# A change to a kernel

A Trainium2 kernel in raw Bass. Each change is traced through the code before it is run; then its result is given, and at the end why.

## The inputs

From the reference program:

~~~python
kernel_name = 'mk_seq_preln_d1_jaxref_r8_09df77'
_drawn_inputs = setup_inputs
def setup_inputs(seed: int=0):
    np.random.seed(seed)
    _w = jnp.asarray
    def _L0_attn_setup():
        import jax, jax.numpy as jnp
        import numpy as np
        HIDDEN = 512
        HEADS = 32
        D_K = HIDDEN // HEADS
        key = jax.random.key(seed)
        ks = jax.random.split(key, 5)
        scale = 1.0 / np.sqrt(HIDDEN)
        x = jax.random.normal(ks[0], (2, 256, HIDDEN), dtype=jnp.float32)
        w_q = jax.random.uniform(ks[1], (HIDDEN, HIDDEN), jnp.float32, -scale, scale)
        w_k = jax.random.uniform(ks[2], (HIDDEN, HIDDEN), jnp.float32, -scale, scale)
        w_v = jax.random.uniform(ks[3], (HIDDEN, HIDDEN), jnp.float32, -scale, scale)
        w_o = jax.random.uniform(ks[4], (HIDDEN, HIDDEN), jnp.float32, -scale, scale)
        return {'x': x, 'w_q': w_q, 'w_k': w_k, 'w_v': w_v, 'w_o': w_o}
    _L0_attn_in = _L0_attn_setup()
    def _L0_ffn_setup():
        import jax, jax.numpy as jnp
        import numpy as np
        import math
        SQRT7 = math.sqrt(7.0)
        EPS = 1e-05
        def int4_quant(x):
            beta = jnp.mean(jnp.abs(x), axis=-1, keepdims=True)
            x_q = jnp.clip(jnp.round(x * SQRT7 / (beta + EPS)), -8, 7)
            return x_q * (beta * SQRT7) / SQRT7
        def int8_quant(x):
            gamma = jnp.max(jnp.abs(x), axis=-1, keepdims=True)
            x_q = jnp.clip(jnp.round(x * 127.0 / (gamma + EPS)), -128, 127)
            return x_q * gamma / 127.0
        def bitlinear(x, w, scale):
            w_mean = jnp.mean(jnp.abs(w))
            w_q = jnp.clip(jnp.round(w / (w_mean + EPS)), -1.0, 1.0)
            w_eff = w_q * w_mean * scale
            return jnp.einsum('...i,oi->...o', x, w_eff)
        key = jax.random.key(seed)
        ks = jax.random.split(key, 4)
        H, I = (512, 1376)
        B, S = (2, 256)
        x = jax.random.normal(ks[0], (B, S, H), dtype=jnp.float32)
        w_gate = jax.random.uniform(ks[1], (I, H), jnp.float32, -1.0, 1.0) / np.sqrt(H)
        w_up = jax.random.uniform(ks[2], (I, H), jnp.float32, -1.0, 1.0) / np.sqrt(H)
        w_down = jax.random.uniform(ks[3], (H, I), jnp.float32, -1.0, 1.0) / np.sqrt(I)
        ones = jnp.ones((1,), jnp.float32)
        return {'x': x, 'w_gate': w_gate, 'w_up': w_up, 'w_down': w_down, 's_gate': ones, 's_up': ones, 's_down': ones}
    _L0_ffn_in = _L0_ffn_setup()
    _d = {'L0_attn_x': _L0_attn_in['x'], 'L0_attn_w_q': _L0_attn_in['w_q'], 'L0_attn_w_k': _L0_attn_in['w_k'], 'L0_attn_w_v': _L0_attn_in['w_v'], 'L0_attn_w_o': _L0_attn_in['w_o'], 'L0_ffn_w_gate': _L0_ffn_in['w_gate'], 'L0_ffn_w_up': _L0_ffn_in['w_up'], 'L0_ffn_w_down': _L0_ffn_in['w_down'], 'L0_ffn_s_gate': _L0_ffn_in['s_gate'], 'L0_ffn_s_up': _L0_ffn_in['s_up'], 'L0_ffn_s_down': _L0_ffn_in['s_down']}
    _x0 = _d['L0_attn_x']
    _d['L0_attn_x'] = jax.random.normal(jax.random.fold_in(jax.random.key(seed), 1), (2, 1024, 512), dtype=_x0.dtype)
    del _x0
    return _d
def setup_inputs(seed=0):
    import zlib
    import numpy as np
    out = dict(_drawn_inputs(seed))
    spreads = {}
    factors = {}
    for name, (base, spread) in spreads.items():
        noise = np.random.default_rng([zlib.crc32(name.encode()), seed]).standard_normal(out[name].shape)
        drawn = base * np.exp(spread * noise) if base else spread * noise
        out[name] = jnp.asarray(drawn.astype(out[name].dtype))
    for name, factor in factors.items():
        out[name] = (out[name] * factor).astype(out[name].dtype)
    return out
~~~

## The kernel

This version passes the check below. Parts that the changes do not touch are left out, as marked.

~~~python
from contextlib import ExitStack
import numpy as np
import concourse.bass as bass
from concourse import mybir
ALU = mybir.AluOpType
ACT = mybir.ActivationFunctionType
AX = mybir.AxisListType
F32 = mybir.dt.float32
BF16 = mybir.dt.bfloat16
FP16 = mybir.dt.float16
I32 = mybir.dt.int32
P = 128
BATCH, SEQ, HID = 2, 1024, 512
HEADS, DK = 32, 16
INTER = 1376
LN_EPS = 1e-5
Q_EPS = 1e-5
SQRT7 = float(np.sqrt(7.0))
MAGIC = 12582912.0
TOK = BATCH * SEQ
TILES = TOK // P
BT = SEQ // P
KT = HID // P
SH = P // DK
SUPERS = BATCH * HEADS // SH
SPB = HEADS // SH
GH = 4
HALF = 512
KEYT = SEQ // P
STEPS = 4 * KEYT
EARLY_TRANSPOSES = {8: 8, 10: 12}
AHEAD = 16
SIDE = 64
PAIRS = SH // 2
ROWS = 3 * DK
AUG = ROWS + 2
AUX_HIGH, AUX_LOW = 32768.0, 8.0
HALF_RANGE = 32768.0
EXPONENT = 0x7F800000
IT = (INTER + P - 1) // P
ILAST = INTER - (IT - 1) * P
MEAN_BANK = (3, 3, 7)
JOBS = 4 * SUPERS
UNITS = 4 * SUPERS
# ... lines 45 to 51 stand in the diff
CHAIN = (1, 0, 2)
NORM_BANK = (7, 6, 3)
CH = INTER // 4
WCOL = KT * INTER
DCOL = IT * HID
def build(nc, x, wqT, wkT, wvT, woT, wgT, wuT, wdT, s_gate, s_up, s_down, out):
    ctx = ExitStack()
    with ctx:
        def sb(name, shape, dt):
            return ctx.enter_context(nc.sbuf_tensor(name, shape, dt))
        def sem(name):
            return ctx.enter_context(nc.semaphore(name))
        parts_d = nc.dram_tensor("parts_d", [SUPERS, 2, SH, 2, DK, SEQ], FP16, kind="Internal").ap()
        att_d = nc.dram_tensor("att_d", [BATCH, 2 * DK, SH, SPB, SEQ], F32, kind="Internal").ap()
        rden_d = nc.dram_tensor("rden_d", [BATCH, SH, SPB, SEQ], F32, kind="Internal").ap()
        XV = sb("XV", [P, 4, 4096], F32)
        QK = sb("QK", [P, 2, PAIRS, 2, SEQ], FP16)
        PB = sb("PB", [P, 3, GH, HALF], F32)
        spl = sb("spl", [P, 2, 3, HALF], FP16)
        qk32 = sb("qk32", [P, 2, HALF], F32)
        Vg = sb("Vg", [P, 2, KEYT, GH, 32], F32)
        wqk = sb("wqk", [P, 2, 2, KT, HID], FP16)
        wo = sb("wo", [P, KT, HID], F32)
        OS = sb("OS", [P, 2, HALF], F32)
        tg = sb("tg", [P, KT, INTER], BF16)
        tu = sb("tu", [P, KT, INTER], BF16)
        td = sb("td", [P, IT, HID], BF16)
        ident = sb("ident", [P, P], F32)
        identb = sb("identb", [P, P], BF16)
        identh = sb("identh", [P, P], FP16)
# ... lines 82 to 90 left out
        nmb = sb("nmb", [P, 4, 2, 2, 2], FP16)
        nmT = sb("nmT", [2 * GH, 2, HALF], FP16)
# ... lines 93 to 112 left out
        def xin(t):
            return XV[:, 3, t % 4 * HID:(t % 4 + 1) * HID] if 4 <= t < 8 else PB[:, 0, t % 4]
        xnr = PB[:, 1]
# ... lines 116 to 121 left out
        DQ = DCOL // 4
# ... lines 123 to 131 left out
        num = [XV[:, 1, :].rearrange("p (g t) -> p g t", g=SPB), XV[:, 2, :].rearrange("p (g t) -> p g t", g=SPB)]
        rdn = QK[:, :, :, :, :].rearrange("p s q h t -> p (s q h t)").bitcast(F32).rearrange(
            "p (b g t) -> p b g t", b=BATCH, g=SPB)
        den = qk32[:, :, 0:256]
        xh = XV[:, 0, 0:1024].rearrange("p (s n) -> p s n", s=2)
        att = XV[:, 0, 1024:2048].rearrange("p (s g t) -> p s g t", s=2, g=SPB)
        junk = XV[:, 0, 2048:2560]
        hin = XV[:, 3, 0:2 * INTER].rearrange("p (s n) -> p s n", s=2)
        rel = XV[:, 3, 2 * INTER:2 * INTER + 2 * CH].rearrange("p (s n) -> p s n", s=2)
        xr = PB[:, 0]
        outt = PB[:, 1, 0:2]
        vgb = Vg[:, :, :, :, :].rearrange("p s k h d -> p (s k h d)").bitcast(BF16)
        xq = vgb[:, 0:1024].rearrange("p (s n) -> p s n", s=2)
        xqT = vgb[:, 1024:2048].rearrange("p (s k t) -> p s k t", s=2, k=KT)
        qi = spl[:, :, :, :].rearrange("p s a n -> p (s a n)").bitcast(BF16)[:, 0:2 * INTER].rearrange("p (s n) -> p s n", s=2)
        qiT = PB[:, 2].rearrange("p h n -> p (h n)").bitcast(BF16)[:, 0:2 * IT * P].rearrange(
            "p (s k t) -> p s k t", s=2, k=IT)
        wraw = [t[:, :, :].rearrange("p k n -> p (k n)").bitcast(F32)[:, 0:KT * HID].rearrange("p (k n) -> p k n", k=KT)
                for t in (td, tu)] + [wo[:, :, :]]
        wv = PB[:, 2].rearrange("p h n -> p (h n)").bitcast(FP16).rearrange("p (a k n) -> p a k n", a=2, k=KT)
        wpart = [wqk[:, 0], wqk[:, 1], wv]
        xparts = [XV[:, b, :].bitcast(FP16).rearrange("p (a k t) -> p a k t", a=2, k=KT) for b in range(BATCH)]
        crow = OS[0:1, :, :].bitcast(FP16).rearrange("p r n -> p (r n)").rearrange("p (r n) -> p r n", r=2)
        ps = ctx.enter_context(nc.psum_tensor("ps", [P, 8, 512], F32))
        x_in = [sem(f"x_in{r}") for r in range(8)]
        s_in, wo_in = sem("s_in"), sem("wo_in")
        raw_in = [sem(f"raw_in{w}") for w in range(3)]
        consts, ident_ok, id_zero = sem("consts"), sem("ident_ok"), sem("id_zero")
        bn_step, stats, var_ok, rs_ready = sem("bn_step"), sem("stats"), sem("var_ok"), sem("rs_ready")
        xn_ready, xt_psum, xt_copy = sem("xn_ready"), sem("xt_psum"), sem("xt_copy")
        v_psum, v_copy = sem("v_psum"), sem("v_copy")
# ... lines 163 to 168 stand in the diff
        aux_set, aux_in = sem("aux_set"), sem("aux_in")
        wn_in, wn_sum, wn_psum, wn_tot = [sem(f"wn_in{w}") for w in range(3)], sem("wn_sum"), sem("wn_psum"), sem("wn_tot")
        wn_pow, wn_step, wn_scale, es_ready = sem("wn_pow"), sem("wn_step"), sem("wn_scale"), sem("es_ready")
        w_high, w_low, xl_ready, v_back = sem("w_high"), sem("w_low"), sem("xl_ready"), sem("v_back")
        vg_ready, vg_ones = sem("vg_ready"), sem("vg_ones")
        s_psum, s_used = sem("s_psum"), sem("s_used")
        nm_ready, nm_step, nm_parts = sem("nm_ready"), sem("nm_step"), sem("nm_parts")
        rows_psum, rows_used = sem("rows_psum"), sem("rows_used")
        nm_in = [sem(f"nm_in{r}") for r in range(2)]
        st_psum, probs, av_done = sem("st_psum"), sem("probs"), sem("av_done")
        os_copy, os_out = sem("os_copy"), [sem(f"os_out{r}") for r in range(2)]
        den_in = [sem(f"den_in{b}") for b in range(2)]
        num_in = [sem(f"num_in{b}") for b in range(2)]
        rdn_in = [sem(f"rdn_in{b}") for b in range(2)]
        den_rec, rden_out = sem("den_rec"), sem("rden_out")
        xr_in = [sem(f"xr_in{r}") for r in range(4)]
        att_ready, o_psum, x2_ready, f_stats = sem("att_ready"), sem("o_psum"), sem("x2_ready"), sem("f_stats")
        f_bn, f_var, f_rs, xh_ready, x_abs = sem("f_bn"), sem("f_var"), sem("f_rs"), sem("xh_ready"), sem("x_abs")
        q_step, xq_ready, xq_psum, xq_copy = sem("q_step"), sem("xq_ready"), sem("xq_psum"), sem("xq_copy")
        g_psum, u_psum, rel_ready, sq_ready = sem("g_psum"), sem("u_psum"), sem("rel_ready"), sem("sq_ready")
        h_ready, hm_step, hs_ready, y_ready, qi_ready = (sem("h_ready"), sem("hm_step"), sem("hs_ready"),
                                                         sem("y_ready"), sem("qi_ready"))
        qt_psum, qt_copy, d_psum, o_ready = sem("qt_psum"), sem("qt_copy"), sem("d_psum"), sem("o_ready")
        out_done = [sem(f"out_done{r}") for r in range(4)]
        scal_ok, down_zero, waits_carried = sem("scal_ok"), sem("down_zero"), sem("waits_carried")
        block = ctx.enter_context(nc.Block())
        def own_wait(eng, semaphore, value):
            eng.wait_ge(semaphore, value)
            eng.sem_inc(waits_carried, 1)
        def first(n, limit):
            return isinstance(n, int) and n < limit
        def step_items(step):
            found = []
            for j in range(4):
                n = (step + AHEAD) * 4 + j
                found.append((n // SUP_ITEMS, n % SUP_ITEMS // UNIT_ITEMS, n % UNIT_ITEMS))
            return found
# ... lines 206 to 214 stand in the diff
            return AV_BANK + (n + 1) % 2
        def job_in(unit):
            n = unit + JOBS_AHEAD
            return n if 0 <= unit and n < JOBS else None
        def tile_bank(t):
            return t % 4 if t < BT else 6 + t % 2
        def pe_tile_transpose(pe, t):
            pe.wait_ge(xn_ready, t + 1)
            back = 4 if t < BT else 2
            if t == BT:
                pe.wait_ge(job_copy, JOBS_AHEAD)
            elif t >= back:
                pe.wait_ge(xt_copy, t - back + 1)
                pe.wait_ge(xl_ready, t - back + 1)
            for k in range(KT):
                last = nc.tensor.transpose(ps[:, tile_bank(t), k * P:(k + 1) * P], xnr[:, t % 4, k * P:(k + 1) * P], ident[:])
            last.then_inc(xt_psum, 1)
        PRODUCTS = ((0, 0), (0, 1), (1, 0))
        def pe_tile_values(pe, t, k):
            if k == 0:
                if t == 0:
                    pe.wait_ge(w_low, 3)
                    pe.wait_ge(scal_ok, 1)
                if t in (0, 4, 8, 12):
                    pe.wait_ge(xt_copy, t + 4)
                    pe.wait_ge(xl_ready, t + 4)
                if t >= 2:
                    pe.wait_ge(v_copy, t - 1)
            for m, (a, b) in enumerate(PRODUCTS):
                last = nc.tensor.matmul(ps[:, 4 + t % 2, :], xparts[t // BT][:, a, k, t % BT * P:(t % BT + 1) * P],
                                        wv[:, b, k, :], start=(k == 0 and m == 0), stop=(k == KT - 1 and m == 2))
            if k == KT - 1:
                last.then_inc(v_psum, 1)
        def pe_mean(pe, w):
            pe.wait_ge(w_tot, w + 1)
            if w == 0:
                pe.wait_ge(wn_tot, 3)
            elif w == 1:
                pe.wait_ge(w_fac, 1)
            nc.tensor.matmul(ps[:, MEAN_BANK[w], 8 * w:8 * w + 1], ones[:], wtot[:, w:w + 1], start=True, stop=True)\
                .then_inc(w_psum, 1)
        def pe_norm(pe, w):
            pe.wait_ge(wn_sum, CHAIN.index(w) + 1)
            nc.tensor.matmul(ps[:, NORM_BANK[w], w:w + 1], ones[:], sqsum[:, w:w + 1], start=True, stop=True)\
                .then_inc(wn_psum, 1)
        def pe_job(pe, n, m):
            sup, qk, half = job_of(n)
# ... lines 262 to 268 stand in the diff
                    pe.wait_ge(xt_copy, 4 + 4 * half)
                    pe.wait_ge(xl_ready, 4 + 4 * half)
                    if n >= 2:
                        pe.wait_ge(job_copy, n - 1)
            group = sup % SPB
            last = nc.tensor.matmul(ps[:, job_bank(n), :], wqk[:, qk, a, k, group * P:(group + 1) * P],
# ... lines 275 to 280 stand in the diff
            set_, half = unit // 2, unit % 2
            at = item_at(sup, unit, k)
            if k == 0:
                if unit == 0:
                    pe.wait_ge(k_stack, sup * 64 + 64)
                if unit < 2:
                    pe.wait_ge(q_stack[half], sup * 64 + 64)
            if at < S_BANKS:
                pe.wait_ge(xt_copy, BT)
                pe.wait_ge(xl_ready, BT)
            else:
                pe.wait_ge(s_used, at - S_BANKS + 1)
            rows = slice(side * SIDE, side * SIDE + ROWS)
            nc.tensor.matmul(ps[:, at % S_BANKS, :],
                             QK[rows, sup % 2, 2 * set_ + p, 0, half * HALF + qt * P:half * HALF + (qt + 1) * P],
                             QK[rows, sup % 2, 2 * set_ + p, 1, kh * HALF:(kh + 1) * HALF],
                             start=True, stop=True).then_inc(s_psum, 1)
        def pe_max_rows(pe, unit):
            pe.wait_ge(nm_parts, unit + 1)
# ... lines 300 to 310 stand in the diff
            last.then_inc(rows_psum, 1)
# ... lines 312 to 318 stand in the diff
                if sup == 0 and unit == 0:
# ... lines 320 to 329 stand in the diff
        def pe_av(pe, sup, step):
            unit, kt = step // KEYT, step % KEYT
            set_, at = unit // 2, sup * 4 + unit
            pe.wait_ge(probs, sup * 4 * STEPS + (4 * step + 4))
# ... lines 334 to 347 stand in the diff
            def item(step, j):
                ahead, unit, k = step_items(step)[j]
                if not (last and ahead):
# ... lines 351 to 376 stand in the diff
            pe.wait_ge(att_ready, t + 1)
            if not first(t, 1):
                pe.wait_ge(x2_ready, t)
            for g in range(SPB):
                last = nc.tensor.matmul(ps[:, 0, :], att[:, r % 2, g, :], wo[:, g, :],
                                        start=(g == 0), stop=(g == SPB - 1))
            last.then_inc(o_psum, 1)
        def pe_xq_transpose(pe, t, r):
            pe.wait_ge(xq_ready, t + 1)
            if not first(t, 2):
                pe.wait_ge(qt_copy, (t - 1) * 2)
            dst = ps[:, 1, :].bitcast(BF16)
            for k in range(KT):
                last = nc.tensor.transpose(dst[:, k * P:(k + 1) * P], xq[:, r % 2, k * P:(k + 1) * P], identb[:])
            last.then_inc(xq_psum, 1)
        def pe_gate_up(pe, t, r):
            pe.wait_ge(xq_copy, t + 1)
            for c in range(4):
                n = t * 4 + c
                for w, bank, ready, used in ((tg, 2, g_psum, rel_ready), (tu, 4, u_psum, h_ready)):
                    if not first(n, 2):
                        pe.wait_ge(used, n - 1)
                    for k in range(KT):
                        last = nc.tensor.matmul(ps[:, bank + c % 2, 0:CH], xqT[:, r % 2, k, :],
                                                w[:, k, c * CH:(c + 1) * CH], start=(k == 0), stop=(k == KT - 1))
                    last.then_inc(ready, 1)
        def pe_inner_transpose(pe, t, r):
            pe.wait_ge(qi_ready, t + 1)
            if not first(t, 1):
                pe.wait_ge(qt_copy, t * 2)
            for k in range(IT):
                n = P if k < IT - 1 else ILAST
                dst = ps[:, 6, :].bitcast(BF16)[0:n, k * P:(k + 1) * P] if k < 8 else \
                    ps[:, 1, :].bitcast(BF16)[0:n, (k - 4) * P:(k - 3) * P]
                last = nc.tensor.transpose(dst, qi[:, r % 2, k * P:k * P + n], identb[:])
                if k in (7, IT - 1):
                    last.then_inc(qt_psum, 1)
        def pe_down(pe, t, r):
# ... lines 415 to 417 left out
            for k in range(IT):
                n = P if k < IT - 1 else ILAST
                last = nc.tensor.matmul(ps[:, 7, :], qiT[0:n, r % 2, k, :], td[0:n, k, :],
                                        start=(k == 0), stop=(k == IT - 1))
            last.then_inc(d_psum, 1)
        def positions(eng, one):
            def at(p, r):
                def tile(delta):
                    t = p + delta
                    return (t, (r + delta) % 4) if not isinstance(t, int) or 0 <= t < TILES else None
# ... lines 428 to 440 left out
        def _(pe):
# ... lines 442 to 451 left out
            for n in range(JOBS_AHEAD):
                for m in range(3 * KT):
                    pe_job(pe, n, m)
                if n == 0:
                    pe.wait_ge(xt_copy, BT)
                    pe.wait_ge(xl_ready, BT)
                    pe_norm(pe, 2)
                if n == 3:
                    pe.wait_ge(s_in, 48)
                    nc.tensor.matmul(ps[:, 4, 0:3], ones[0:1, :], srow[:], start=True, stop=True).then_inc(s_psum3, 1)
            pe_mean(pe, 0)
            pe.wait_ge(ident_ok, 3)
            item = 0
            def items(n):
                for k in range(item, item + n):
                    pe_scores(pe, 0, k // UNIT_ITEMS, k % UNIT_ITEMS)
                return item + n
            for t in range(TILES):
# ... lines 470 to 472 left out
                for k in range(KT):
                    pe_tile_values(pe, t, k)
                    item = items(1)
                    if item == 44:
                        pe_max_rows(pe, 0)
                if t == 4:
                    pe_mean(pe, 1)
            for sup in range(SUPERS):
                pe_superunit(pe, sup, sup == SUPERS - 1)
            pe.wait_ge(os_copy, UNITS)
            pe.wait_ge(s_used, SUP_ITEMS * SUPERS)
            pe.wait_ge(rows_used, UNITS)
            pe.wait_ge(wo_in, 64)
            for w in range(3):
                pe.wait_ge(w_tern[w], 4)
            pe.wait_ge(w_fac, 3)
            def one(tile):
                stage(tile, 0, lambda t, r: pe_gate_up(pe, t, r))
                stage(tile, -1, lambda t, r: pe_inner_transpose(pe, t, r))
                stage(tile, 2, lambda t, r: pe_attention_out(pe, t, r))
                stage(tile, 1, lambda t, r: pe_xq_transpose(pe, t, r))
                stage(tile, -1, lambda t, r: pe_down(pe, t, r))
            positions(pe, one)
        def act_tile_copy(act, t):
            b = t // BT
            if t == BT:
                act.wait_ge(w_tern[0], 4)
                act.wait_ge(w_tern[1], 4)
            act.wait_ge(xt_psum, t + 1)
            nc.scalar.activation(xparts[b][:, 0, :, t % BT * P:(t % BT + 1) * P],
                                 ps[:, tile_bank(t), :].rearrange("p (k t) -> p k t", k=KT), ACT.Copy, scale=X_SCALE)\
                .then_inc(xt_copy, 1)
        def act_value_copy(act, t):
            act.wait_ge(v_psum, t + 1)
            if t == 0:
                act.wait_ge(v_back, 1)
            if t == 4:
                act.wait_ge(w_tern[0], 1)
            nc.scalar.activation(XV[:, 3 - t // BT, t % BT * HID:(t % BT + 1) * HID], ps[:, 4 + t % 2, :], ACT.Copy,
                                 scale=vback[:, 1:2])\
                .then_inc(v_copy, 1)
        def act_job(act, n):
# ... lines 515 to 521 stand in the diff
            nc.scalar.activation(wpart[w][:, 0].bitcast(BF16), wraw[w], ACT.Square, accum_out=sqsum[:, w:w + 1])\
                .then_inc(wn_sum, 1)
        def act_weights(act, w, c, n):
            act.wait_ge(wn_scale, CHAIN.index(w) + 1)
            act.wait_ge(wn_sum, CHAIN.index(w) + 1)
            nc.scalar.activation(wpart[w][:, 0, :, c:c + n], wraw[w][:, :, c:c + n], ACT.Copy, scale=wscale[:, w:w + 1])\
                .then_inc(w_high, 1)
        def wsum_first(w, q):
            return q == (GATE_ORDER[0] if w == 0 else 0)
        def act_abs(act, w, q):
            if w == 1 and q == 0:
                act.wait_ge(w_low, 4)
            if wsum_first(w, q):
                act.wait_ge(raw_in[w], 16 * (4, 1, 5)[w])
                if w == 2:
                    act.wait_ge(down_zero, 1)
            nc.scalar.activation(ternq(w, q), raw(w, q), ACT.Abs, accum_out=wsum[:, w, q:q + 1]).then_inc(w_abs, 1)
        def act_round(act, w, q):
            if wsum_first(w, q):
                act.wait_ge(consts, 3)
                act.wait_ge(w_fac, w + 1)
            act.wait_ge(w_abs, 4 * w + 4)
            nc.scalar.activation(raw(w, q), raw(w, q), ACT.Identity, bias=magic[:], scale=wrec[:, w:w + 1])\
                .then_inc(w_round[w], 1)
        exp_reg = nc.scalar.alloc_register("exp_reg")
        def act_exp(act, sup, step, i):
            n = sup * 4 * STEPS + 4 * step + i
            at = sup * STEPS + step
# ... lines 550 to 565 stand in the diff
                at, r = sup * 4 + step // KEYT, step % KEYT
                if r == 2 and at + 1 < UNITS:
# ... lines 568 to 579 stand in the diff
                act_sums(act, UNITS - 1)
        def act_abs_x(act, t, r):
            act.wait_ge(xh_ready, t + 1)
            if not first(t, 2):
                act.wait_ge(xq_ready, t - 1)
            if not first(t, 1):
                act.wait_ge(x_abs, t)
            nc.scalar.activation(junk, xh[:, r % 2, :], ACT.Abs, accum_out=bsum[:, r % 2:r % 2 + 1]).then_inc(x_abs, 1)
        def act_xq_copy(act, t, r):
            act.wait_ge(xq_psum, t + 1)
            if not first(t, 2):
                act.wait_ge(u_psum, (t - 1) * 4)
            nc.scalar.activation(xqT[:, r % 2].rearrange("p k t -> p (k t)"), ps[:, 1, :].bitcast(BF16)[:, 0:HID],
                                 ACT.Copy).then_inc(xq_copy, 1)
        def act_gate(act, t, r):
            for c in range(4):
                n = t * 4 + c
                act.wait_ge(g_psum, n + 1)
                if not first(n, 2):
                    act.wait_ge(h_ready, n - 1)
                nc.scalar.activation(rel[:, c % 2, :], ps[:, 2 + c % 2, 0:CH], ACT.Relu,
                                     scale=agu[:, r % 2, 0:1]).then_inc(rel_ready, 1)
                act.wait_ge(rel_ready, n + 1)
                nc.scalar.activation(rel[:, c % 2, :], rel[:, c % 2, :], ACT.Square).then_inc(sq_ready, 1)
        def act_inner_round(act, t, r):
            act.wait_ge(hs_ready, t + 1)
            nc.scalar.activation(hin[:, r % 2, :], hin[:, r % 2, :], ACT.Identity, bias=magic[:],
                                 scale=hm[:, r % 2, 5:6]).then_inc(y_ready, 1)
        def act_inner_copy(act, t, r):
# ... lines 609 to 611 left out
            nc.scalar.activation(qiT[:, r % 2, 0:8, :].rearrange("p k t -> p (k t)"), ps[:, 6, :].bitcast(BF16),
                                 ACT.Copy).then_inc(qt_copy, 1)
            act.wait_ge(qt_psum, t * 2 + 2)
            src = ps[:, 1, :].bitcast(BF16)
            nc.scalar.activation(qiT[:, r % 2, 8:10, :].rearrange("p k t -> p (k t)"), src[:, 4 * P:6 * P], ACT.Copy)
            nc.scalar.activation(qiT[0:ILAST, r % 2, 10, :], src[0:ILAST, 6 * P:7 * P], ACT.Copy).then_inc(qt_copy, 1)
        @block.scalar
        def _(act):
# ... lines 620 to 632 left out
            act_job(act, 0)
            act_abs(act, 0, GATE_ORDER[0])
            act_job(act, 1)
            act_abs(act, 0, GATE_ORDER[1])
            act_job(act, 2)
            act_abs(act, 0, GATE_ORDER[2])
            act_weights(act, 2, 0, HID)
            act_job(act, 3)
            act_abs(act, 0, GATE_ORDER[3])
            act_job(act, 4)
            act_weights(act, 1, 256, 256)
            act_job(act, 5)
            act_round(act, 0, GATE_ORDER[0])
            act_round(act, 0, GATE_ORDER[1])
            for t in range(TILES):
# ... lines 648 to 706 left out
        def dve_factor(dve, w):
            dve.wait_ge(w_psum, w + 1)
            nc.vector.tensor_scalar(wmean[:, w:w + 1], ps[:, MEAN_BANK[w], 8 * w:8 * w + 1], 1.0 / (INTER * HID), None, ALU.mult)\
# ... lines 710 to 715 left out
            nc.vector.reciprocal(wrec[:, w:w + 1], wrec[:, w:w + 1]).then_inc(w_fac, 1)
        def dve_total_squares(dve, w):
            c = CHAIN.index(w)
            dve.wait_ge(wn_psum, c + 1)
            nc.vector.tensor_scalar(sqtot[:, w:w + 1], ps[:, NORM_BANK[w], w:w + 1], 1e-30, None, ALU.max).then_inc(wn_tot, 1)
# ... lines 721 to 742 left out
        def dve_weights(dve, w, c, n, order):
            dve.wait_ge(w_high, order)
            nc.vector.scalar_tensor_tensor(out=wpart[w][:, 1, :, c:c + n], in0=wraw[w][:, :, c:c + n], scalar=wscale[:, w:w + 1],
                                           in1=wpart[w][:, 0, :, c:c + n], op0=ALU.mult, op1=ALU.subtract).then_inc(w_low, 1)
        def dve_tile_rest(dve, t):
            dve.wait_ge(xt_copy, t + 1)
            high = xparts[t // BT][:, 0, :, t % BT * P:(t % BT + 1) * P]
            nc.vector.scalar_tensor_tensor(out=xparts[t // BT][:, 1, :, t % BT * P:(t % BT + 1) * P],
                                           in0=ps[:, tile_bank(t), :].rearrange("p (k t) -> p k t", k=KT), scalar=X_SCALE,
                                           in1=high, op0=ALU.mult, op1=ALU.subtract).then_inc(xl_ready, 1)
        def dve_round(dve, w, q):
            if q == 0:
                dve.wait_ge(w_fac, w + 1)
# ... lines 756 to 762 left out
        def dve_max(dve, sup, unit, k):
            qt, p, side, kh = item_of(k)
            idx = qt * 4 + side * 2 + p
# ... lines 766 to 770 left out
            nc.vector.tensor_reduce(mx[:, v % 2, idx, kh:kh + 1], ps[:, at % S_BANKS, :], AX.X, ALU.max).then_inc(s_used, 1)
            if k == UNIT_ITEMS - 1:
# ... lines 773 to 792 left out
        def dve_x2(dve, t, r):
            dve.wait_ge(o_psum, t + 1)
            dve.wait_ge(xr_in[r], xr_count(t, r))
            nc.vector.tensor_tensor(xr[:, r, :], ps[:, 0, :], xr[:, r, :], ALU.add).then_inc(x2_ready, 1)
# ... lines 797 to 827 left out
        def dve_inner(dve, t, r):
            for c in range(4):
# ... lines 830 to 834 left out
                nc.vector.tensor_tensor(hin[:, r % 2, c * CH:(c + 1) * CH], ps[:, 4 + c % 2, 0:CH], rel[:, c % 2, :],
# ... lines 836 to 861 left out
        def dve_out(dve, t, r):
# ... lines 863 to 865 left out
            nc.vector.scalar_tensor_tensor(out=outt[:, r % 2, :], in0=ps[:, 7, :], scalar=hm[:, r % 2, 6:7],
# ... lines 867 to 870 left out
        def _(dve):
# ... lines 872 to 906 left out
            nc.vector.tensor_copy(scal[:], ps[:, 4, 0:3]).then_inc(scal_ok, 1)
# ... lines 908 to 913 left out
            for k in range(4 * AHEAD):
                dve_max(dve, 0, k // UNIT_ITEMS, k % UNIT_ITEMS)
# ... lines 916 to 953 left out
        def pool_split_job(pool, n):
            s = n % 2
            own_wait(pool, job_copy, n + 1)
            if n >= 2:
                own_wait(pool, parts_out[s], 32 * (n // 2))
            cast(spl[:, s, 0, :], qk32[:, s, :]).then_inc(spl_step, 1)
            own_wait(pool, spl_step, n + 1)
            nc.gpsimd.tensor_tensor(spl[:, s, 1, :], qk32[:, s, :], spl[:, s, 0, :], ALU.subtract).then_inc(job_split, 1)
# ... lines 962 to 978 left out
        def pool_values(pool, sup, set_, batch, group):
# ... lines 980 to 984 left out
            src = src[:, :, bass.ds(group * P + set_ * 64, 64)].rearrange("p k (h d) -> p k h d", h=GH)
            nc.gpsimd.tensor_copy(Vg[:, set_, :, :, 0:DK], src).then_inc(vg_ready, 1)
        def pool_superunit(pool, sup, batch, group, nbatch, ngroup, last):
            for step in range(0, STEPS, KEYT):
                at = sup * 4 + step // KEYT
                if at + 1 < UNITS:
                    pool_split_max(pool, (at + 1) // 4, (at + 1) % 4)
                if job_in(at - 1):
                    pool_split_job(pool, job_in(at - 1))
                if step == 0:
                    own_wait(pool, av_done, sup * STEPS)
                    pool_values(pool, sup, 1, batch, group)
# ... lines 997 to 1003 left out
        def pool_att(pool, t, r):
# ... lines 1005 to 1007 left out
            else:
                b, at = t // 8, (t % 8) * P
                flat = XV[:, 1:3, :].rearrange("p a n -> p (a n)")
                a = flat[:, bass.ds(b * 4096, 4096)].rearrange("p (g t) -> p g t", g=SPB)[:, :, bass.ds(at, P)]
                flat = rdn.rearrange("p b g t -> p (b g t)")
                d = flat[:, bass.ds(b * 4096, 4096)].rearrange("p (g t) -> p g t", g=SPB)[:, :, bass.ds(at, P)]
# ... lines 1014 to 1030 left out
        def _(pool):
# ... lines 1032 to 1053 left out
            g.memset(Vg[:, :, :, :, :], 1.0).then_inc(vg_ones, 1)
# ... lines 1055 to 1065 left out
            for job in range(1, JOBS_AHEAD):
# ... lines 1067 to 1074 left out
            own_wait(pool, v_copy, TILES)
            for sup in range(SUPERS):
                pool_superunit(pool, sup, sup // SPB, sup % SPB, (sup + 1) // SPB, (sup + 1) % SPB, sup == SUPERS - 1)
# ... lines 1078 to 1081 left out
        def sp_parts_out(sp, n):
            sup, qk, half = job_of(n)
            sp.wait_ge(job_split, n + 1)
            for part in range(2):
                dst = parts_d[sup, qk, :, part, :, half * HALF:(half + 1) * HALF]
                sp.dma_start(dst, spl[:, n % 2, part, :]).then_inc(parts_out[n % 2], 16)
        def sp_stack(sp, sup, qk, start, n, landed):
            heads = parts_d[sup, qk].rearrange("(p s) a d t -> s (a d) p t", s=2)
            for side in range(2):
                at = side * SIDE
                high, both = heads[side, 0:DK, :, start:start + n], heads[side, :, :, start:start + n]
                for first_row, src in ((0, high), (DK, both)) if qk == 0 else ((0, both), (2 * DK, high)):
                    rows = src.shape[0]
                    sp.dma_start(QK[at + first_row:at + first_row + rows, sup % 2, :, qk, start:start + n], src)\
# ... lines 1096 to 1102 left out
        def sp_stack_q(sp, sup, half):
            sp.wait_ge(parts_out[half], sup * 64 + 64)
            sp_stack(sp, sup, 0, half * HALF, HALF, q_stack[half])
        def sp_aux_rows(sp, buf):
            sp.wait_ge(aux_set, 2)
            for side in range(2):
                for r in range(2):
                    row = side * SIDE + ROWS + r
                    sp.dma_start(QK[row:row + 1, buf, :, 1, :],
                                 crow[:, r, :].unsqueeze(1).broadcast_to([1, PAIRS, SEQ])).then_inc(aux_in, 16)
        def sp_max_rows(sp, at):
            sup, unit = at // 4, at % 4
            set_, half = unit // 2, unit % 2
            sp.wait_ge(rows_used, at + 1)
            for side in range(2):
                row = side * SIDE + ROWS
                sp.dma_start(QK[row:row + 2, sup % 2, 2 * set_:2 * set_ + 2, 0, half * HALF:(half + 1) * HALF],
                             nmT[side * GH:(side + 1) * GH, at % 2, :]).then_inc(nm_in[half], 16)
        def sp_sums_out(sp, at):
            unit, batch, group = at % 4, at // 4 // SPB, at // 4 % SPB
            gl, half = unit // 2, unit % 2
            dst = att_d[batch, :, gl * GH:(gl + 1) * GH, group, half * HALF:(half + 1) * HALF]
            sp.wait_ge(os_copy, at + 1)
            sp.dma_start(dst.rearrange("x h t -> h x t"), OS[:, at % 2, :]).then_inc(os_out[at % 2], 16)
        def sp_superunit(sp, sup, last):
            for unit in range(4):
                at = sup * 4 + unit
                n = job_in(at - 1)
# ... lines 1131 to 1134 left out
                if at + 1 < UNITS:
# ... lines 1136 to 1148 left out
            if last:
                sp_sums_out(sp, UNITS - 1)
# ... lines 1151 to 1156 left out
        def sp_rdn_in(sp, b):
            sp.wait_ge(rden_out, 16 * b + 16)
            for g in range(SPB):
# ... lines 1160 to 1163 left out
        def sp_tail_loads(sp):
# ... lines 1165 to 1167 left out
            for g in range(SPB):
                sp.dma_start(wo[:, g, :], woT[g * P:(g + 1) * P, :].rearrange("(h d) n -> d h n", d=DK)).then_inc(wo_in, 16)
            for r in range(2):
                sp.wait_ge(os_out[r], 32 * SPB + 16)
            sp_den_in(sp, 0)
        def sp_down_loads(sp):
            w = wdT[0:(IT - 1) * P, :].rearrange("(k p) n -> p k n", p=P)
            half = 2 * DQ
            for s, c0 in ((0, 0), (3, half)):
                k0, off = c0 // HID, c0 % HID
                dst, src_k, c = XV[:, s, 0:half], k0, 0
                if off:
                    sp.dma_start(dst[:, 0:HID - off], w[:, k0, off:HID]).then_inc(raw_in[2], 16)
                    c, src_k = HID - off, k0 + 1
                n = min((half - c) // HID, IT - 1 - src_k)
                sp.dma_start(dst[:, c:c + n * HID].rearrange("p (k n) -> p k n", n=HID), w[:, src_k:src_k + n, :])\
                    .then_inc(raw_in[2], 16)
                c, src_k = c + n * HID, src_k + n
                if src_k < IT - 1:
                    sp.dma_start(dst[:, c:half], w[:, src_k, 0:half - c]).then_inc(raw_in[2], 16)
                else:
                    sp.dma_start(dst[0:ILAST, c:half], wdT[(IT - 1) * P:, :]).then_inc(raw_in[2], 16)
        @block.sync
        def _(sp):
# ... lines 1192 to 1212 left out
            sp.dma_start(raw_u.rearrange("p (k n) -> p k n", k=KT), wuT.rearrange("(k p) n -> p k n", p=P))\
# ... lines 1214 to 1257 left out
            for r in range(4):
                sp.wait_ge(out_done[r], 4 * TILES)
# ... lines 1260 to 1278 left out
~~~

## The check

Each version is built for the chip and then run in the instruction-level simulator with its race detector on. The run must end, and the outputs must be finite and agree with the reference within bounds. A version can fail by a data race, a semaphore race, a deadlock, NaN or inf, wrong values, a read of memory that it has not written, or a refusal by the build. The simulator fills memory that was never written with NaN and refuses most reads of bytes that still belong to an earlier tile.

## Change 1, to the kernel above

~~~diff
--- before.py
+++ after.py
@@ -45,7 +45,7 @@
 UNIT_ITEMS = 32
 SUP_ITEMS = 4 * UNIT_ITEMS
 JOBS_AHEAD = 6
-S_BANKS, T_BANK, T_BANKS, AV_BANK = 3, 3, 3, 6
+S_BANKS, T_BANK, T_BANKS, AV_BANK, JOB_BANK = 3, 3, 3, 6, 7
 X_SCALE = 1024.0
 W_SCALE = 16.0
 GATE_ORDER = (3, 2, 0, 1)
@@ -163,6 +163,7 @@
         w_abs, w_tot, w_psum, w_fac, w_step = sem("w_abs"), sem("w_tot"), sem("w_psum"), sem("w_fac"), sem("w_step")
         w_round, w_min, w_tern = ([sem(f"{name}{w}") for w in range(3)] for name in ("w_round", "w_min", "w_tern"))
         s_psum3 = sem("s_psum3")
+        job_top = sem("job_top")
         job_psum, job_copy, job_split, spl_step = sem("job_psum"), sem("job_copy"), sem("job_split"), sem("spl_step")
         parts_out = [sem(f"parts_out{r}") for r in range(2)]
         k_stack, q_stack = sem("k_stack"), [sem(f"q_stack{h}") for h in range(2)]
@@ -206,9 +207,20 @@
         def item_at(sup, unit, k):
             return sup * SUP_ITEMS + unit * UNIT_ITEMS + k
         def item_of(k):
-            return k // 8, k // 4 % 2, 1 - k % 2, k // 2 % 2
-        def av_bank(unit):
-            return AV_BANK + unit % 2
+            return k % 16 // 4, k // 2 % 2, 1 - k // 16, k % 2
+        def ring_of_scores(n):
+            return n + (min((n - 8) // UNIT_ITEMS + 1, UNITS - 1) if n >= 8 else 0)
+        def ring_of_rows(unit):
+            return (unit - 1) * (UNIT_ITEMS + 1) + 8
+        def pe_ring_free(pe, q):
+            q -= T_BANKS
+            if q < 0:
+                return
+            before = min((q - 8) // (UNIT_ITEMS + 1) + 1, UNITS - 1) if q >= 8 else 0
+            if before and q == ring_of_rows(before):
+                pe.wait_ge(rows_used, before + 1)
+            else:
+                pe.wait_ge(probs, q - before + 1)
         def job_of(n):
             return n // 4, 1 - n % 4 // 2, n % 2
         def job_bank(n):
@@ -262,7 +274,8 @@
             k, (a, b) = m // 3, PRODUCTS[m % 3]
             if m == 0:
                 if n >= JOBS_AHEAD:
-                    pe.wait_ge(rows_used, n - JOBS_AHEAD + 2)
+                    pe.wait_ge(rows_used, 1)
+                    pe.wait_ge(job_copy, n)
                     pe.wait_ge(w_low, 5)
                 else:
                     pe.wait_ge(w_low, 2 - qk)
@@ -275,6 +288,23 @@
                                     xparts[sup // SPB][:, b, k, half * HALF:(half + 1) * HALF],
                                     start=(m == 0), stop=(m == 3 * KT - 1))
             if m == 3 * KT - 1:
+                last.then_inc(job_psum, 1)
+        def pe_job_half(pe, n, m):
+            sup, qk, half = job_of(n)
+            k, (a, b) = m % 12 // 3, PRODUCTS[m % 3]
+            if m == 12:
+                pe.wait_ge(job_top, n - JOBS_AHEAD + 1)
+            if m == 0:
+                pe.wait_ge(rows_used, 1)
+                pe.wait_ge(job_copy, n)
+                pe.wait_ge(w_low, 5)
+            group, rows = sup % SPB, slice(m // 12 * SIDE, m // 12 * SIDE + SIDE)
+            last = nc.tensor.matmul(ps[:, JOB_BANK, :], wqk[rows, qk, a, k, group * P:(group + 1) * P],
+                                    xparts[sup // SPB][rows, b, k, half * HALF:(half + 1) * HALF],
+                                    start=(m == 0), stop=(m == 6 * KT - 1))
+            if m == 3 * KT - 1:
+                last.then_inc(job_top, 1)
+            if m == 6 * KT - 1:
                 last.then_inc(job_psum, 1)
         def pe_scores(pe, sup, unit, k):
             qt, p, side, kh = item_of(k)
@@ -300,11 +330,11 @@
             if unit == 0:
                 pe.wait_ge(xt_copy, TILES)
                 pe.wait_ge(xl_ready, TILES)
-            elif unit == 1:
-                pe.wait_ge(rows_used, 1)
+                bank = JOB_BANK
             else:
-                pe.wait_ge(os_copy, unit - 1)
-            dst = ps[0:2 * GH, av_bank(unit + (1 if unit == 0 else 0)), :].bitcast(FP16)
+                pe_ring_free(pe, ring_of_rows(unit))
+                bank = T_BANK + ring_of_rows(unit) % T_BANKS
+            dst = ps[0:2 * GH, bank, :].bitcast(FP16)
             for qt in range(4):
                 last = nc.tensor.transpose(dst[:, qt * P:(qt + 1) * P],
                                            nmb[:, qt, :, :, :].rearrange("p s a h -> p (s a h)"), identh[:])
@@ -312,7 +342,7 @@
         def pe_scoresT(pe, sup, step, i):
             unit, kt = step // KEYT, step % KEYT
             set_, half = unit // 2, unit % 2
-            side, p = i // 2, i % 2
+            side, p = i % 2, i // 2
             n = sup * 4 * STEPS + 4 * step + i
             if kt == 0 and i == 0:
                 pe.wait_ge(nm_in[half], sup * 64 + 32 * (set_ + 2))
@@ -320,10 +350,9 @@
                     pe.wait_ge(aux_in, 128)
                     pe.wait_ge(v_copy, TILES)
                     pe.wait_ge(w_fac, 2)
-            if n >= T_BANKS:
-                pe.wait_ge(probs, n - T_BANKS + 1)
+            pe_ring_free(pe, ring_of_scores(n))
             rows = slice(side * SIDE, side * SIDE + AUG)
-            nc.tensor.matmul(ps[:, T_BANK + n % T_BANKS, :],
+            nc.tensor.matmul(ps[:, T_BANK + ring_of_scores(n) % T_BANKS, :],
                              QK[rows, sup % 2, 2 * set_ + p, 1, kt * P:(kt + 1) * P],
                              QK[rows, sup % 2, 2 * set_ + p, 0, half * HALF:(half + 1) * HALF],
                              start=True, stop=True).then_inc(st_psum, 1)
@@ -334,14 +363,14 @@
             if kt == 0:
                 if unit % 2 == 0:
                     pe.wait_ge(vg_ready, sup * 2 + (set_ + 1))
-                if job_in(at - 1):
-                    pe.wait_ge(job_copy, job_in(at - 1) + 1)
-                if at > 0:
-                    pe.wait_ge(rows_used, at + 1)
-                if at == UNITS - 1:
-                    pe.wait_ge(w_fac, 3)
+                if at == 0:
+                    pe.wait_ge(job_copy, JOBS_AHEAD)
+                    pe.wait_ge(xt_copy, TILES)
+                    pe.wait_ge(xl_ready, TILES)
+                else:
+                    pe.wait_ge(os_copy, at)
             for h in range(GH):
-                last = nc.tensor.matmul(ps[32 * h:32 * h + 32, av_bank(at), :], Vg[:, set_, kt, h, :],
+                last = nc.tensor.matmul(ps[32 * h:32 * h + 32, AV_BANK, :], Vg[:, set_, kt, h, :],
                                         PB[:, (sup * STEPS + step) % 3, h, :], start=(kt == 0), stop=(kt == KEYT - 1))
             last.then_inc(av_done, 1)
         def pe_superunit(pe, sup, last):
@@ -351,26 +380,41 @@
                     pe_scores(pe, sup + ahead, unit, k)
             for step in range(STEPS):
                 at, r = sup * 4 + step // KEYT, step % KEYT
-                item(step, 0)
+                first_piece = 3 * r
+                def piece(i):
+                    if job_in(at):
+                        pe_job_half(pe, job_in(at), first_piece + i)
                 pe_scoresT(pe, sup, step, 0)
-                if job_in(at) and r >= 2:
-                    for m in range(2 * r - 4, 2 * r - 2):
-                        pe_job(pe, job_in(at), m)
-                item(step, 1)
-                item(step, 2)
-                pe_scoresT(pe, sup, step, 1)
-                pe_scoresT(pe, sup, step, 2)
+                if r < 4:
+                    item(step, 0)
+                    pe_scoresT(pe, sup, step, 1)
+                    pe_scoresT(pe, sup, step, 2)
+                    item(step, 1)
+                    piece(0)
+                    pe_scoresT(pe, sup, step, 3)
+                    piece(1)
+                    item(step, 2)
+                    piece(2)
+                    item(step, 3)
+                else:
+                    piece(0)
+                    item(step, 0)
+                    pe_scoresT(pe, sup, step, 1)
+                    pe_scoresT(pe, sup, step, 2)
+                    piece(1)
+                    item(step, 1)
+                    pe_scoresT(pe, sup, step, 3)
+                    item(step, 2)
+                    piece(2)
+                    item(step, 3)
+                if last and step == 20:
+                    pe_mean(pe, 2)
                 if step > 0:
                     pe_av(pe, sup, step - 1)
                 elif sup > 0:
                     pe_av(pe, sup - 1, STEPS - 1)
-                item(step, 3)
-                pe_scoresT(pe, sup, step, 3)
                 if r == 1 and at + 1 < UNITS:
                     pe_max_rows(pe, at + 1)
-                if last and step == 20:
-                    pe.wait_ge(rows_used, UNITS)
-                    pe_mean(pe, 2)
             if last:
                 pe_av(pe, sup, STEPS - 1)
         def pe_attention_out(pe, t, r):
@@ -515,7 +559,8 @@
             act.wait_ge(job_psum, n + 1)
             if n >= 2:
                 act.wait_ge(job_split, n - 1)
-            nc.scalar.activation(qk32[:, n % 2, :], ps[:, job_bank(n), :], ACT.Copy,
+            bank = job_bank(n) if n < JOBS_AHEAD else JOB_BANK
+            nc.scalar.activation(qk32[:, n % 2, :], ps[:, bank, :], ACT.Copy,
                                  scale=1.0 / (X_SCALE * W_SCALE)).then_inc(job_copy, 1)
         def act_squares(act, w):
             act.wait_ge(wn_in[w], 16)
@@ -550,16 +595,17 @@
             act.wait_ge(st_psum, n + 1)
             if i == 0 and at >= 3:
                 act.wait_ge(av_done, at - 2)
-            nc.scalar.activation(PB[:, at % 3, 2 * (i % 2) + i // 2, :], ps[:, T_BANK + n % T_BANKS, :],
+            nc.scalar.activation(PB[:, at % 3, i, :], ps[:, T_BANK + ring_of_scores(n) % T_BANKS, :],
                                  ACT.Exp, scale=exp_reg).then_inc(probs, 1)
         def act_sums(act, at):
             act.wait_ge(av_done, KEYT * (at + 1))
             act.wait_ge(os_out[at % 2], 16 * (at // 2 + 1))
-            nc.scalar.activation(OS[:, at % 2, :], ps[:, av_bank(at), :], ACT.Copy).then_inc(os_copy, 1)
+            nc.scalar.activation(OS[:, at % 2, :], ps[:, AV_BANK, :], ACT.Copy).then_inc(os_copy, 1)
         def act_rows(act, at):
             act.wait_ge(rows_psum, at + 1)
             act.wait_ge(nm_in[at % 2], 32 * (at // 2 + 1))
-            nc.scalar.activation(nmT[:, at % 2, :], ps[0:2 * GH, av_bank(at + (1 if at == 0 else 0)), :].bitcast(FP16)[:, 0:HALF],
+            bank = T_BANK + ring_of_rows(at) % T_BANKS if at else JOB_BANK
+            nc.scalar.activation(nmT[:, at % 2, :], ps[0:2 * GH, bank, :].bitcast(FP16)[:, 0:HALF],
                                  ACT.Copy).then_inc(rows_used, 1)
         def act_superunit(act, sup, last):
             for step in range(STEPS):
@@ -568,12 +614,12 @@
                     act_rows(act, at + 1)
                 act_exp(act, sup, step, 0)
                 act_exp(act, sup, step, 1)
-                if r == 0 and job_in(at - 1):
-                    act_job(act, job_in(at - 1))
-                if r == 1 and at > 0:
+                act_exp(act, sup, step, 2)
+                if r == 7 and job_in(at):
+                    act_job(act, job_in(at))
+                act_exp(act, sup, step, 3)
+                if r == 0 and at > 0:
                     act_sums(act, at - 1)
-                act_exp(act, sup, step, 2)
-                act_exp(act, sup, step, 3)
                 if last and step in (12, 14, 16, 18):
                     act_abs(act, 2, (step - 12) // 2)
             if last:
~~~

### Trace

1. Inventory, in diff order.
- `JOB_BANK = 7` and the semaphore `job_top` are added.
- `item_of` is reordered. `av_bank` gives way to ring helpers over banks 3 to 5.
- `pe_job` waits for n >= 6 change. `pe_job_half` is added, with K=64 pieces into bank 7.
- `pe_max_rows` uses bank 7 for unit 0 and ring slots afterwards.
- `pe_scoresT` swaps side and p and uses ring banks.
- `pe_av` is fixed on bank 6 with new waits.
- `pe_superunit` is reordered, and `pe_mean(pe, 2)` moves and loses its `rows_used` wait.
- `act_job`, `act_exp`, `act_sums`, `act_rows` and `act_superunit` follow in bank and order.

2. `item_of`: does it still cover a unit? For k=0..31, side is 1 for k<16 and 0 after. Within each 16, qt=0..3, p=0,1, kh=0,1, which gives 32 distinct tuples. `idx = qt * 4 + side * 2 + p` is computed from the same function in `dve_max`, and the printed combine happens only at `k == UNIT_ITEMS - 1`. Slot k still uses bank `at % S_BANKS`, guarded by `s_used`. The order is harmless.

3. Ring numbering. UNITS is 32. For n=7 the slot is 7. Rows of unit 1 take slot 8, and n=8 takes 9. For n=39 the slot is 39+1=40, rows of unit 2 take 33+8=41, and n=40 takes 42. At the end, rows of unit 31 take 30*33+8=998; n=967 takes 967+30=997 and n=968 takes 999. The cap of 31 holds n=1000 at 1031 and n=1023 at 1054. PE issues rows of `at + 1` after the four `pe_scoresT` of r=1, which is after n=32at+7. Slots therefore follow issue order without gap or overlap.

4. `pe_ring_free`: is the right reader awaited? Slot 8 looks at q=5 and waits `probs >= 6`, which is exp of n=5. Slot 11 (n=10) looks at q=8, before=1, equal to `ring_of_rows(1)`, so it waits `rows_used >= 2`. Since unit 0 contributes the first count, that is the copy of unit 1. Slot 12 looks at q=9 and waits `probs >= 9`, exp of n=8. Slot 999 looks at 996: before=(988)//33+1=30, so `probs >= 967`, exp n=966, whose slot is 966+30=996. Each bank is released by its own reader.

5. ACT reads the same slots. `act_exp` uses `ring_of_scores(n)`, and `act_rows` uses `ring_of_rows(at)` or `JOB_BANK` for 0. ACT runs rows of `at + 1` at r=2 before exp 0. PE has issued those transposes at the end of r=1 and needs their copy only at the third score of r=2. Could that close a cycle? The transposes wait `nm_parts`; items run 16 steps ahead, so the maxima of that unit were issued long before. No cycle appears.

6. PB slots. Formerly side=i//2, p=i%2 and slot 2*(i%2)+i//2, which is 2p+side. Now i = 2p+side and the slot is i. `pe_av` reads h under the same meaning. The guard `av_done` at i=0 precedes all four writes on the in-order ACT queue.

7. `pe_job_half`. m=0..11 use partitions 0:64 and m=12..23 use 64:128, with k=m%12//3 from 0 to 3 and all three products, so each half contraction is complete. `start` is only at m=0, `stop` at m=23. The PSUM page of the Trainium skill warns that two row tiles writing one bank at once collide. At m=12 the wait is `job_top >= n - 5`: n=6 needs 1, n=31 needs 26, and the increment sits on the m=11 matmul itself. The row tiles are thus separated. Operand starts at partition 64 with 64 rows are a legal row tile.

8. Bank 7 over time. Job 6 waits `rows_used >= 1`, closing the unit 0 rows, and `job_copy >= 6`. Rows of unit 0 wait `xt_copy` and `xl_ready` of 16, covering tile transposes there. They are called at item 44, t=10, k=3, and the early-transpose table indicates tile 15 is already issued; this bank and these waits equal the old ones (`av_bank(1)` was 7). Job n later waits `job_copy >= n`, the copy of n-1. `act_job` reads bank 7 after `job_psum >= n + 1`, now raised at m=23.

9. Piece counts and progress. Each r issues m=3r, 3r+1, 3r+2; r=0 starts at 0, r=4 starts at 12, r=7 ends at 23. ACT at r=7 does exp 0,1,2, then the job, then exp 3. PE issues score 3 before piece 2, needing only exp 0 of that step, so `job_psum` arrives. In the next unit piece 0 waits `job_copy`, which ACT performs without needing that unit. `act_job` needs `job_split >= n - 1`, the split Pool does in unit at-1. Pool takes `job_in(at - 1)` one unit later, unchanged and matching the copy.

10. Bank 6. `pe_av` for at=0 waits `job_copy >= 6`, `xt_copy` and `xl_ready` 16, covering jobs and tiles there. For at>0, kt=0 it waits `os_copy >= at`. PE issues that matmul at r=1; the last AV of the former unit is issued at r=0, and ACT copies it after exp 3 of r=0. PE's four scores of r=1 do not need that copy, and ACT needs nothing of r=1 for it. No deadlock. `os_out` for the previous sums is two units old; the SP lines deciding its exact place are left out.

11. `pe_mean(pe, 2)` writes bank 7 at unit 30. Is the removed `rows_used >= 32` needed? Rows now live in banks 3 to 5. The last job is 31, in unit 25. `w_tot >= 3` depends on the ACT abs calls at steps 12 to 18, which follow `act_job(31)` on ACT, so bank 7's reader is ordered before. The mean now precedes AV of step 19, yet abs at step 18 needs only `av_done` up to the sixteenth step of that superunit, already issued. The removed `w_fac >= 3` in `pe_av` protected bank 7, which AV no longer uses; the tail still waits for it.

12. Feed of later data. K and Q jobs of sup s occupy units 4s-6 to 4s-3. Its items begin in unit 4s-2 with half 0, and half 1 in 4s-1, after Pool's split in 4s-2. The SP reuse waits for QK are left out, but the job splits and the score counters keep their totals and unit placement. The tail waits `os_copy`, `s_used`, `rows_used` and `w_fac`, and `os_copy >= 32` comes after every exp, freeing banks 0 to 7.

13. Weighing. No step leaves a fault. The riskiest access is the second row tile of a job into bank 7, closed by `pe.wait_ge(job_top, n - JOBS_AHEAD + 1)`; the ring slot after a row transpose is next, closed by `rows_used >= before + 1`. The remaining doubt is in SP, Pool and DVE lines that are left out. The forecast is a pass.

Verdict before the run: it passes the check (chance of passing: 84 in 100).

### Result

The version passed the check. It also gave the right result on a Trainium2 chip.

## Why change 1 passed

A near version failed with a data race:

~~~text
PsumBankConflict: PSUM bank conflict (core 0): PE WRITE(ps) and the earlier PE WRITE(ps) both use PSUM bank 7, partitions 0-31, and nothing orders them: the earlier instruction is PE instruction #413 and engine PE is only synchronized with PE instructions through #408. PSUM collision: two Tensor Engine matmuls from different row tiles (stationary operands at SBUF partitions 0 and 64, tiling mode 64x128) write the same PSUM bank quadrant (partitions 0-127 and 0-127) without ordering. The PE array runs different row tiles of one tiling mode concurrently; on trn2 this is NRT error 1004 (PSUM_COLLISION) at 4 or more fp32 columns per matmul and silently wrong sums at 1-2 columns.
[cut]
~~~

From that version to this one (the hunks that bear on the fault; 5 others are left out):

~~~diff
--- before.py
+++ after.py
@@ -165,4 +164,5 @@
         w_round, w_min, w_tern = ([sem(f"{name}{w}") for w in range(3)] for name in ("w_round", "w_min", "w_tern"))
         s_psum3 = sem("s_psum3")
+        job_top = sem("job_top")
         job_psum, job_copy, job_split, spl_step = sem("job_psum"), sem("job_copy"), sem("job_split"), sem("spl_step")
         parts_out = [sem(f"parts_out{r}") for r in range(2)]
@@ -292,13 +292,17 @@
         def pe_job_half(pe, n, m):
             sup, qk, half = job_of(n)
-            k, (a, b) = m // 6, PRODUCTS[m // 2 % 3]
+            k, (a, b) = m % 12 // 3, PRODUCTS[m % 3]
+            if m == 12:
+                pe.wait_ge(job_top, n - JOBS_AHEAD + 1)
             if m == 0:
                 pe.wait_ge(rows_used, 1)
                 pe.wait_ge(job_copy, n)
                 pe.wait_ge(w_low, 5)
-            group, rows = sup % SPB, slice(m % 2 * SIDE, m % 2 * SIDE + SIDE)
+            group, rows = sup % SPB, slice(m // 12 * SIDE, m // 12 * SIDE + SIDE)
             last = nc.tensor.matmul(ps[:, JOB_BANK, :], wqk[rows, qk, a, k, group * P:(group + 1) * P],
                                     xparts[sup // SPB][rows, b, k, half * HALF:(half + 1) * HALF],
                                     start=(m == 0), stop=(m == 6 * KT - 1))
+            if m == 3 * KT - 1:
+                last.then_inc(job_top, 1)
             if m == 6 * KT - 1:
                 last.then_inc(job_psum, 1)
~~~

The easiest break is PSUM bank 7. `pe_job_half` feeds it from two row tiles: m = 0 to 11 use stationary rows 0:64, and m = 12 to 23 use rows 64:128.

The PSUM skill page states the rule. Two TensorE writes from different row tiles of one tiling mode into one bank and quadrant collide, and software must order them. Being on one PE queue is not enough.

Here each job changes tile once. At m = 12, `pe.wait_ge(job_top, n - JOBS_AHEAD + 1)` waits for the increment attached to the m = 11 matmul. Job 6 needs 1 and job 31 needs 26, one increment per job. The change back to rows 0:64 is held by `pe.wait_ge(job_copy, n)`, because the ACT copy of job n - 1 follows its m = 23 matmul.

The near version picked the half with `m % 2`, so the tile changed at every piece, and it had no `job_top`. Its message names bank 7, stationary operands at partitions 0 and 64, and tiling mode 64x128. It places the earlier write at PE instruction #413, with PE synchronized only through #408. Likely the pair is two adjacent pieces of one job; the message does not name the pieces. Message and skill page agree on the harm. The version shown gave the right result on the chip; the near version on a chip: not run.

The trace in hindsight. The forecast was right. Step 7 decided it, with the `job_copy` wait in step 8 for the change back between jobs. The ring numbers hold on recount: slots 8, 9, 40, 41, 42, then 997, 998, 999, 1031 and 1054, and slot 999 waits `probs >= 967`.

Step 2 is false in "the printed combine happens only at": only the test `if k == UNIT_ITEMS - 1:` is printed, and the body is left out. Step 8 guessed from the early-transpose table that tile 15 was already issued. Step 10 is also false in "PE's four scores of r=1 do not need that copy": the fourth waits through `pe_ring_free` for exp 0 of r=1, which ACT runs after `act_sums`. No deadlock follows, because of PE's work `act_sums` needs only the AV that PE issued at r=0, and its `os_out` wait is for sums two units old. Steps 10 and 12 left the SP placement of `os_out` and the QK reuse open, and step 11 relied on the unprinted `w_tot` producer. The pass shows no fault from these in the checked run.

To carry over. When a contraction is split into halves on different SBUF row ranges that accumulate in one PSUM bank, find, at every change of row tile in both directions, a wait that the completion of the last matmul of the other tile satisfies, or an explicit drain.
